# A change to a kernel

A Trainium2 kernel in raw Bass. Each change is traced through the code before it is run; then its result is given, and at the end why.

## The kernel

This version passes the check below. Parts that the changes do not touch are left out, as marked.

~~~python
from contextlib import ExitStack
import concourse.bass as bass
from concourse import mybir
F32 = mybir.dt.float32
F32R = mybir.dt.float32r
I32 = mybir.dt.int32
U32 = mybir.dt.uint32
ALU = mybir.AluOpType
ACT = mybir.ActivationFunctionType
AX = mybir.AxisListType
P = 128
LN_EPS = 1e-5
# ... lines 13 to 28 left out
def fill_numbers(B):
    at, count = {}, {"X": 0, "Y": 0}
    for i in range(-2, B + 1):
        for step, bank in ORDER:
# ... lines 33 to 36 left out
def wait_apart(eng, w, sem, count):
    if isinstance(count, int):
        eng.wait_ge(sem, count)
        return
    eng.compute_val(count)
    eng.wait_ge(w["sem"], w["n"])
    eng.wait_ge(sem, count)
def attention(nc, ctx, w, io):
    B, S, D = io["x"].shape
# ... lines 46 to 50 left out
    def number(step, i, back=0):
# ... lines 52 to 57 left out
        for back in (0, 1):
# ... lines 59 to 62 left out
    def sb(name, shape, dt=F32):
        return ctx.enter_context(nc.sbuf_tensor(name, shape, dt))
    def sem(name):
        return ctx.enter_context(nc.semaphore(name))
# ... lines 67 to 111 left out
    psX = ctx.enter_context(nc.psum_tensor("psX", [P, 512], F32))
    psY = ctx.enter_context(nc.psum_tensor("psY", [P, 512], F32))
# ... lines 114 to 118 left out
        sem(n) for n in ("xb_ready", "rstd1_ready", "x1b_ready", "rstd2_ready", "x2_stored"))
    negmax_ready, shift_ready, rsum_ready = sem("negmax_ready"), sem("shift_ready"), sem("rsum_ready")
    t1_ready, st1_ready, mv1_ready, ve1_ready, x1_ready = (
        sem(n) for n in ("t1_ready", "st1_ready", "mv1_ready", "ve1_ready", "x1_ready"))
    t2_ready, st2_ready, mv2_ready, ve2_ready, x2_ready = (
        sem(n) for n in ("t2_ready", "st2_ready", "mv2_ready", "ve2_ready", "x2_ready"))
# ... lines 125 to 139 left out
    def _(sp):
        for dst, src in w["loads"]:
            sp.dma_start(dst, src).then_inc(w["sem"], 16)
        def one(i, p, steps):
            later = not isinstance(i, int) or i > -2
            if "qk1" in steps:
                if later:
                    sp.wait_ge(filled["Y"], number("v1", i, 1))
                sp.dma_start(xTb[:], io["xT"][:, bass.ds((i + 2) * S, S)]).then_inc(xT_in, 16)
                if later:
                    sp.wait_ge(xb_ready, i + 2)
                sp.dma_start(xrow[:], x_t[bass.ds(i + 2, 1)].rearrange("b p t d -> p (b t) d")).then_inc(xrow_in, 16)
            if isinstance(i, int) and i == 0:
                sp.wait_ge(w["empty_ready"], 3)
                for dst, src in w["background"]:
                    sp.dma_start(dst, src).then_inc(w["background_in"], 16)
            if "k2" in steps:
                if not isinstance(i, int) or i > -1:
                    sp.wait_ge(filled["Y"], number("v2", i, 1))
                sp.dma_start(ctxb[:], io["ctxT"][:, bass.ds((i + 1) * SC, SC)]).then_inc(ctx_in, 16)
                q = 1 - p
                for n in (number("k2", i), number("q2", i), 64 * (i + 1), 16 * (i + 2), CH * i):
                    sp.compute_val(n)
                if not isinstance(i, int) or i >= 0:
                    sp.wait_ge(kst_in, 64 * (i + 1))
                    sp.wait_ge(qrep_in, 64 * (i + 1))
                sp.wait_ge(taken["Y"], number("k2", i))
                sp.dma_start(kd.rearrange("c p s -> p c s"), ksplit[:].bitcast(F32)).then_inc(kd_in, 16)
                sp.wait_ge(taken["X"], number("q2", i))
                sp.dma_start(qd.rearrange("c p s -> p c s"), qsplit[:].bitcast(F32)).then_inc(qd_in, 16)
                sp.wait_ge(kd_in, 16 * (i + 2))
                if not isinstance(i, int) or i >= 1:
                    sp.wait_ge(scores_done, CH * i)
                for c in range(4):
                    sp.dma_start(kst[32 * c:32 * c + 32, q].bitcast(F32),
                                 kd[c % 2].rearrange("(g r) s -> r g s", g=G)).then_inc(kst_in, 16)
                sp.wait_ge(qd_in, 16 * (i + 2))
                if not isinstance(i, int) or i >= 0:
                    sp.wait_ge(qst_ready, i + 1)
                for c in range(4):
                    sp.dma_start(qrep[32 * c:32 * c + 32],
                                 qd[c // 2].rearrange("(g r) s -> r g s", g=G)).then_inc(qrep_in, 16)
        rounds(sp, one)
    @block.tensor
    def _(pe):
        def mm(out_, l, r, start=True, stop=True, **k):
            return nc.tensor.matmul(out_, l, r, start=start, stop=stop, **k)
# ... lines 187 to 216 left out
                    last = nc.tensor.transpose(bank[:, n * P:(n + 1) * P], x1[:, n, :], w["ident"])
# ... lines 218 to 236 left out
                    last = nc.tensor.transpose(bank[:, g * P:(g + 1) * P], oS[:, g, n * P:(n + 1) * P], w["ident"])
# ... lines 238 to 240 left out
                    last = nc.tensor.transpose(bank[:, n * P:(n + 1) * P], att[:, n].rearrange("p h e -> p (h e)"), w["ident"])
# ... lines 242 to 248 left out
                    last = nc.tensor.transpose(bank[:, n * P:(n + 1) * P], x2s[:, n, :], w["ident"])
# ... lines 250 to 265 left out
        def times_v(i, p, c):
# ... lines 267 to 270 left out
            for j in range(J):
                last = mm(psO[32 * j:32 * j + 32, g, :], vaug[:, p, kt, G * g + j, :], p2[:, c % NP2, j * S:(j + 1) * S],
                          start=kt == 0, stop=kt == KT - 1, tile_position=(0, 32 * j), skip_group_check=True)
            last.then_inc(pv_done, 1)
        def one(i, p, steps):
            cross = not isinstance(i, int) or 0 <= i < B
            for c in range(CH):
                if cross and c + 1 < CH:
                    scores(i, p, c + 1)
                if cross and c == CH - 1 and "k2" in steps:
                    scores(i + 1, 1 - p, 0)
                for name, _ in SLOTS.get(c, ()):
                    if name in steps:
                        step(name, i, p)
                if cross:
                    times_v(i, p, c)
            if isinstance(i, int) and i == -1:
                scores(0, 0, 0)
        pe.wait_ge(w["sem"], w["n"])
        pe.wait_ge(heads_ready, 1)
        pe.wait_ge(vaug_cleared, 2)
        rounds(pe, one)
    @block.scalar
    def _(act):
        def one(i, p, steps):
            cross = not isinstance(i, int) or 0 <= i < B
            for c in range(CH):
                if cross:
                    act.wait_ge(scores_done, CH * i + c + 1)
                    if c >= NP2 or not isinstance(i, int) or i > 0:
                        act.wait_ge(pv_done, CH * i + c + 1 - NP2)
                    nc.scalar.activation(p2[:, c % NP2, :], psS[:, c % 2, :], ACT.Exp, scale=SCALE,
                                         bias=-CEILING).then_inc(probs_ready, 1)
                if c == 3 and "qk1" in steps:
                    act.wait_ge(filled["X"], number("qk1", i))
                    nc.scalar.activation(qkT1[:, 0, :], psX[:, 0:S], ACT.Identity, bias=w["bcol"][:, 0:1])
                    nc.scalar.activation(qkT1[:, 1, :], psX[:, S:2 * S], ACT.Identity,
                                         bias=w["bcol"][:, 1:2]).then_inc(taken["X"], 1)
                if c == 7 and "s1" in steps:
                    act.wait_ge(shift_ready, i + 3)
                    for n in range(QT):
                        last = nc.scalar.activation(p1[:, n, :], psY[:, n * S:(n + 1) * S], ACT.Exp, scale=SCALE,
                                                    bias=shift1[:, n:n + 1], accum_out=sum1[:, n:n + 1])
                    last.then_inc(taken["Y"], 1)
        act.wait_ge(w["sem"], w["n"])
        rounds(act, one)
    @block.vector
    def _(dve):
        V = nc.vector
# ... lines 320 to 324 left out
        def split(name, i, dst, n, bias, high_ready):
            bank = read(name, i)
            V.tensor_scalar(dst[:, 0, :], bank[:, 0:n], bias, None, ALU.add).then_inc(high_ready, 1)
            dve.wait_ge(high_ready, i + 2)
            took(name, V.scalar_tensor_tensor(dst[:, 1, :], bank[:, 0:n], bias, dst[:, 0, :].bitcast(F32),
                                              ALU.add, ALU.subtract))
        def statistics(src, src_ready, st, st_ready, mv, mv_ready, ve, ve_ready, count):
            dve.wait_ge(src_ready, count)
            for n in range(QT):
                last = V.bn_stats(st[:, n, :], src[:, n, :])
            last.then_inc(st_ready, 1)
            wait_apart(dve, w, st_ready, count)
            for n in range(QT):
                last = V.bn_aggr(mv[:, n, :], st[:, n, :])
            last.then_inc(mv_ready, 1)
            dve.wait_ge(mv_ready, count)
            V.tensor_scalar(ve[:], mv[:, :, 1], LN_EPS, None, ALU.add).then_inc(ve_ready, 1)
        def outputs(half, count):
            dve.wait_ge(pv_done, count)
            V.tensor_copy(oS[:, 2 * half:2 * half + 2], psO[:, 2 * half:2 * half + 2]).then_inc(o_taken, 1)
        def step(name, i, p):
            if name == "k2":
                if not isinstance(i, int) or i >= 0:
# ... lines 348 to 350 left out
            elif name == "q2":
                if not isinstance(i, int) or i >= 0:
# ... lines 353 to 355 left out
            elif name in ("T0", "T1"):
# ... lines 357 to 360 left out
                took(name, V.tensor_tensor(att[:, n], T[:, :, 0:E], rden[:, n, :].unsqueeze(2).broadcast_to([P, H, E]), ALU.mult))
            elif name == "v2":
                if not isinstance(i, int) or i > 0:
                    dve.wait_ge(pv_done, CH * i)
                bank = read(name, i)
                took(name, V.tensor_tensor(vaug[:, 1 - p, :, :, 0:E], bank[:].rearrange("p (t h e) -> p t h e", t=KT, h=H),
                                           w["bv2"][:].rearrange("p (h e) -> p h e", h=H).unsqueeze(1).broadcast_to([P, KT, H, E]),
                                           ALU.add))
            elif name == "aT":
                took(name, V.tensor_copy(aT[:], read(name, i)[:, 0:S]))
            elif name == "v1":
                took(name, V.tensor_tensor(v1[:], read(name, i)[:, 0:QT * D].rearrange("p (t d) -> p t d", t=QT),
                                           w["bv1"][:].unsqueeze(1).broadcast_to([P, QT, D]), ALU.add))
            elif name == "y2":
                bank = read(name, i)
                dve.wait_ge(x1b_ready, i)
                V.tensor_tensor(t2[:], bank[:, 0:QT * D].rearrange("p (t d) -> p t d", t=QT), x1b_of(i - 1), ALU.add).then_inc(t2_ready, 1)
# ... lines 378 to 380 left out
            elif name == "s1":
# ... lines 382 to 385 left out
                V.tensor_scalar(shift1[:], negmax1[:], SCALE, None, ALU.mult).then_inc(shift_ready, 1)
            elif name == "nq":
                took(name, V.tensor_reduce(w["qnorm"][:, bass.ds(i + 1, 1)], read(name, i)[:, 0:S], AX.X, ALU.max))
            elif name == "nk":
                took(name, V.tensor_reduce(w["knorm"][:, bass.ds(i + 1, 1)], read(name, i)[:], AX.X, ALU.max))
# ... lines 391 to 398 left out
            elif name == "y1":
# ... lines 400 to 402 left out
                for n in range(QT):
                    last = V.scalar_tensor_tensor(t1[:, n, :], bank[:, n * D:(n + 1) * D], rsum1[:, n:n + 1], xb[:, n, :],
                                                  ALU.mult, ALU.add)
# ... lines 406 to 409 left out
            elif name == "lg":
                took(name, V.tensor_copy(w["logits"][:, bass.ds(QT * (i - 1), QT), :],
                                         read(name, i)[:, 0:8 * QT].rearrange("p (t e) -> p t e", t=QT)))
            elif name == "x1T":
                dve.wait_ge(rstd1_ready, i + 3)
                if not isinstance(i, int) or i > -2:
                    dve.wait_ge(x1b_ready, i + 2)
                for n in range(QT):
                    last = V.tensor_scalar(x1[:, n, :], t1[:, n, :], mv1[:, n, 0:1], rstd1[:, n:n + 1], ALU.subtract, ALU.mult)
                last.then_inc(x1_ready, 1)
                took(name, V.tensor_copy(x1T_of(i + 2), read(name, i)[:, 0:S]))
        def x1b_of(b):
            return w["x1b"][:, bass.ds(b, 1)].rearrange("p b t d -> p (b t) d")
        def one(i, p, steps):
            cross = not isinstance(i, int) or 0 <= i < B
            if not isinstance(i, int) or i >= 1:
                outputs(1, CH * i)
            for c in range(CH):
                for name, _ in SLOTS.get(c, ()):
                    if name in steps and name != "qk1":
                        step(name, i, p)
                if c == 6 and "y2" in steps:
                    dve.wait_ge(rstd2_ready, i)
                    if not isinstance(i, int) or i >= 2:
                        dve.wait_ge(x2_stored, i - 1)
                    for n in range(QT):
                        last = V.tensor_scalar(x2s[:, n, :], t2[:, n, :], mv2[:, n, 0:1], rstd2[:, n:n + 1], ALU.subtract, ALU.mult)
                    last.then_inc(x2_ready, 1)
                if c == 9 and cross:
                    outputs(0, CH * i + 8)
        dve.wait_ge(w["sem"], w["n"])
        V.tensor_copy(w["heads"][:], w["same_head"]).then_inc(heads_ready, 1)
        rounds(dve, one)
    @block.gpsimd
    def _(pool):
        Q = nc.gpsimd
        def one(i, p, steps):
            if "qk1" in steps:
                pool.wait_ge(xrow_in, 16 * (i + 3))
                if not isinstance(i, int) or i > -2:
                    pool.wait_ge(t1_ready, i + 2)
                Q.tensor_tensor(xb[:], xrow[:], w["bo1"][:].unsqueeze(1).broadcast_to([P, QT, D]), ALU.add).then_inc(xb_ready, 1)
            if "k2" in steps:
                if not isinstance(i, int) or i >= 0:
                    pool.wait_ge(filled["X"], number("nk", i, 1))
                pool.wait_ge(khigh_ready, i + 2)
                Q.tensor_tensor(sk[:], ksplit[:, 0, :].bitcast(F32), ksplit[:, 0, :].bitcast(F32), ALU.mult).then_inc(sk_ready, 1)
                pool.wait_ge(qhigh_ready, i + 2)
                Q.tensor_tensor(sq[:], qsplit[:, 0, :].bitcast(F32), qsplit[:, 0, :].bitcast(F32), ALU.mult).then_inc(sq_ready, 1)
            if "y2" in steps:
                pool.wait_ge(ve2_ready, i)
                Q.tensor_tensor(rstd2[:], ve2[:], half[:], ALU.pow).then_inc(rstd2_ready, 1)
            if "k2" in steps:
                pool.wait_ge(qrep_in, 64 * (i + 2))
                if not isinstance(i, int) or i >= 1:
                    wait_apart(pool, w, scores_done, CH * i)
                for j in range(J):
                    last = Q.tensor_scalar(qst[:, 1 - p, :, j, :], qrep[:], w["place"][:, j:j + 1], 1.0, ALU.mult, ALU.mult)
                last.then_inc(qst_ready, 1)
            if "y2" in steps:
                pool.wait_ge(x2_ready, i)
                Q.tensor_copy(w["x2"][:, bass.ds(QT * (i - 1), QT), 0:D], x2s[:]).then_inc(x2_stored, 1)
            if "qk1" in steps:
                pool.wait_ge(ve1_ready, i + 3)
                Q.tensor_tensor(rstd1[:], ve1[:], half[:], ALU.pow).then_inc(rstd1_ready, 1)
                pool.wait_ge(x1_ready, i + 3)
                Q.tensor_tensor(x1b_of(i + 2), x1[:], w["bo2"][:].unsqueeze(1).broadcast_to([P, QT, D]), ALU.add).then_inc(x1b_ready, 1)
        def x1b_of(b):
            return w["x1b"][:, bass.ds(b, 1)].rearrange("p b t d -> p (b t) d")
        Q.memset(vaug[:, :, :, :, E:32], 0.0).then_inc(vaug_cleared, 1)
        pool.wait_ge(vaug_cleared, 1)
        Q.memset(vaug[:, :, :, :, E:E + 1], 1.0).then_inc(vaug_cleared, 1)
        Q.memset(half[:], -0.5)
        Q.memset(w["empty"][:, 0:D], 0.0).then_inc(w["empty_ready"], 1)
        Q.memset(w["empty"][:, D:D + 4].bitcast(I32), B * S).then_inc(w["empty_ready"], 1)
        Q.iota(w["x2"][:, :, D:D + 4].bitcast(I32), [[P, B * QT], [0, 4]], base=0, channel_multiplier=1).then_inc(w["empty_ready"], 1)
        pool.wait_ge(w["sem"], w["n"])
        rounds(pool, one)
        pool.wait_ge(x2_stored, B)
def exact_attention(nc, ctx, w, io):
    B, S, D = io["x"].shape
# ... lines 491 to 493 left out
    def sb(name, shape, dt=F32):
        return ctx.enter_context(nc.sbuf_tensor(name, shape, dt))
    def sem(name):
        return ctx.enter_context(nc.semaphore("e_" + name))
# ... lines 498 to 527 left out
    psX = ctx.enter_context(nc.psum_tensor("e_psX", [P, 512], F32))
    psY = ctx.enter_context(nc.psum_tensor("e_psY", [P, 512], F32))
# ... lines 530 to 537 left out
        sem(n) for n in ("max_scores_done", "maximum_taken", "scores_done", "probs_ready", "pv_done"))
    o_taken, ve2_ready, rstd2_ready, x2_ready, step_done = (
        sem(n) for n in ("o_taken", "ve2_ready", "rstd2_ready", "x2_ready", "dve_step_done"))
    CLEARED = 5
    def for_batches(eng, one):
        eng.wait_ge(decided, 1)
        flag = eng.value_load(unbounded[0:1, 0:1], min_val=0, max_val=1)
        with eng.If(flag > 0):
            with eng.Fori(0, B) as b:
                eng.wait_ge(start, b + CLEARED)
                one(b)
    block = ctx.enter_context(nc.Block())
    @block.sync
    def _(sp):
        def one(b):
            sp.dma_start(ctxb[:], io["ctxT"][:, bass.ds(b * SC, SC)]).then_inc(ctx_in, 16)
            sp.wait_ge(took["k2"], b + 1)
            sp.dma_start(kd.rearrange("c p s -> p c s"), ksplit[:].bitcast(F32)).then_inc(kd_in, 16)
            sp.wait_ge(took["q2"], b + 1)
            sp.dma_start(qd.rearrange("c p s -> p c s"), qsplit[:].bitcast(F32)).then_inc(qd_in, 16)
            sp.wait_ge(kd_in, 16 * (b + 1))
            for c, part in enumerate((0, 1, 0)):
                sp.dma_start(kst[32 * c:32 * c + 32].bitcast(F32), kd[part].rearrange("(g r) s -> r g s", g=G)).then_inc(kst_in, 16)
            sp.wait_ge(qd_in, 16 * (b + 1))
            for c, part in enumerate((0, 0, 1)):
                for j in range(J):
                    r = 32 * c + E * j
                    sp.dma_start(qst[r:r + E, :, j, :].bitcast(F32),
                                 qd[part].rearrange("(g r) s -> r g s", g=G)[E * j:E * j + E]).then_inc(qst_in, 16)
            sp.wait_ge(took["mT"], b + 1)
            sp.dma_start(md, msplit[:].bitcast(F32)).then_inc(md_in, 16)
            sp.wait_ge(md_in, 16 * (b + 1))
            for j in range(J):
                r = 96 + E * j
                sp.dma_start(qst[r:r + 2, :, j, :].bitcast(F32),
                             md[G * j:G * j + G].rearrange("g r s -> r g s")).then_inc(mst_in, 16)
        for_batches(sp, one)
    @block.tensor
    def _(pe):
        def mm(out_, l, r, start_=True, stop=True, **k):
            return nc.tensor.matmul(out_, l, r, start=start_, stop=stop, **k)
        pe.wait_ge(worst_ready, 1)
        nc.tensor.transpose(psX[0:1, 0:P], worst[:], w["ident"]).then_inc(worst_turned, 1)
        def one(b):
            x1T_b = w["x1T"][:, bass.ds(b, 1)].rearrange("p b s -> p (b s)")
            pe.wait_ge(ctx_in, 16 * (b + 1))
            mm(psY[:], w["wk2"][:], ctxb[:]).then_inc(done["k2"], 1)
            mm(psX[:, 0:S], w["wq2"][:], x1T_b).then_inc(done["q2"], 1)
            pe.wait_ge(took["q2"], b + 1)
            for t in range(KT):
                last = mm(psX[:, t * D:(t + 1) * D], ctxb[:, t * P:(t + 1) * P], w["wv2"][:])
# ... lines 589 to 593 left out
            for n in range(MAXIMA):
# ... lines 595 to 597 left out
                mm((psY, psX)[n % 2][:], qst[0:96, g, j, t * P:(t + 1) * P], kst[0:96, g, :]).then_inc(max_done, 1)
            pe.wait_ge(max_taken, MAXIMA * (b + 1))
            for t in range(QT):
                last = nc.tensor.transpose(psY[0:H, t * P:(t + 1) * P], m2[:, t].rearrange("p j g -> p (j g)"), w["ident"])
            last.then_inc(done["mT"], 1)
            pe.wait_ge(mst_in, 64 * (b + 1))
            for c in range(CHUNKS):
# ... lines 605 to 607 left out
                for jj in range(J // 2):
                    last = mm(psS[:, c % 2, jj * 2 * S:(jj + 1) * 2 * S], kst[:, g, kt * P:(kt + 1) * P], qst[:, g, 2 * jj:2 * jj + 2, :])
                last.then_inc(scores_done, 1)
                pe.wait_ge(probs_ready, CHUNKS * b + c + 1)
                for j in range(J):
                    last = mm(psO[32 * j:32 * j + 32, g, :], vaug[:, kt, G * g + j, :], p2[:, c % 2, j * S:(j + 1) * S],
# ... lines 614 to 616 left out
            for n, (name, bank) in enumerate((("T0", psX), ("T1", psY))):
                for g in range(G):
                    last = nc.tensor.transpose(bank[:, g * P:(g + 1) * P], oS[:, g, n * P:(n + 1) * P], w["ident"])
                last.then_inc(done[name], 1)
            pe.wait_ge(took["T1"], b + 1)
            for n in range(QT):
                last = nc.tensor.transpose(psX[:, n * P:(n + 1) * P], att[:, n].rearrange("p h e -> p (h e)"), w["ident"])
            last.then_inc(done["aT"], 1)
            pe.wait_ge(took["aT"], b + 1)
            for n in range(QT):
                last = mm(psY[:, n * D:(n + 1) * D], aT[:, n * P:(n + 1) * P], w["wo2"][:])
            last.then_inc(done["y2"], 1)
            pe.wait_ge(x2_ready, b + 1)
            for n in range(QT):
                last = nc.tensor.transpose(psX[:, n * P:(n + 1) * P], x2s[:, n, :], w["ident"])
            last.then_inc(done["x2T"], 1)
            pe.wait_ge(took["x2T"], b + 1)
            for n in range(QT):
                last = mm(psY[:, 8 * n:8 * n + 8], x2T[:, n * P:(n + 1) * P], w["router"][:])
            last.then_inc(done["lg"], 1)
        for_batches(pe, one)
    @block.scalar
    def _(act):
        def one(b):
            for c in range(CHUNKS):
                if c >= 2:
                    act.wait_ge(pv_done, CHUNKS * b + c - 1)
                act.wait_ge(scores_done, CHUNKS * b + c + 1)
                nc.scalar.activation(p2[:, c % 2, :], psS[:, c % 2, :], ACT.Exp, scale=SCALE).then_inc(probs_ready, 1)
        for_batches(act, one)
    @block.vector
    def _(dve):
        V = nc.vector
        V.tensor_tensor(prod[:], w["qnorm"][:], w["knorm"][:], ALU.mult).then_inc(step_done, 1)
# ... lines 651 to 655 left out
        V.tensor_reduce(worst_all[:], psX[0:1, 0:P], AX.X, ALU.max).then_inc(step_done, 1)
# ... lines 657 to 659 left out
        def one(b):
# ... lines 661 to 668 left out
            def split(name, dst, bank, n, bias):
                read(name, bank)
                link(V.tensor_scalar(dst[:, 0, :], bank[:, 0:n], bias, None, ALU.add))
                V.scalar_tensor_tensor(dst[:, 1, :], bank[:, 0:n], bias, dst[:, 0, :].bitcast(F32),
                                       ALU.add, ALU.subtract).then_inc(took[name], 1)
            split("k2", ksplit, psY, SC, w["bcol"][:, 3:4])
            split("q2", qsplit, psX, S, w["bcol"][:, 2:3])
            V.tensor_tensor(vaug[:, :, :, 0:E], read("v2", psX)[:].rearrange("p (t h e) -> p t h e", t=KT, h=H),
                            w["bv2"][:].rearrange("p (h e) -> p h e", h=H).unsqueeze(1).broadcast_to([P, KT, H, E]),
                            ALU.add).then_inc(took["v2"], 1)
            for n in range(MAXIMA):
                g, j, t = n // (J * QT), n // QT % J, n % QT
                dve.wait_ge(max_done, MAXIMA * b + n + 1)
                V.tensor_reduce(m2[:, t, j, g:g + 1], (psY, psX)[n % 2][:], AX.X, ALU.max).then_inc(max_taken, 1)
            read("mT", psY)
            link(V.tensor_scalar(msplit[:, 0, :], psY[0:H, 0:S], -1.0, None, ALU.mult))
            V.scalar_tensor_tensor(msplit[:, 1, :], psY[0:H, 0:S], -1.0, msplit[:, 0, :].bitcast(F32),
                                   ALU.mult, ALU.subtract).then_inc(took["mT"], 1)
            dve.wait_ge(pv_done, CHUNKS * (b + 1))
            V.tensor_copy(oS[:], psO[:]).then_inc(o_taken, 1)
            for n, (name, bank) in enumerate((("T0", psX), ("T1", psY))):
                T = read(name, bank)[:].rearrange("p (h c) -> p h c", c=32)
                link(V.reciprocal(rden[:, n, :], T[:, :, E]))
                V.tensor_tensor(att[:, n], T[:, :, 0:E], rden[:, n, :].unsqueeze(2).broadcast_to([P, H, E]),
                                ALU.mult).then_inc(took[name], 1)
            V.tensor_copy(aT[:], read("aT", psX)[:, 0:S]).then_inc(took["aT"], 1)
            link(V.tensor_tensor(t2[:], read("y2", psY)[:, 0:QT * D].rearrange("p (t d) -> p t d", t=QT),
                                 w["x1b"][:, bass.ds(b, 1)].rearrange("p b t d -> p (b t) d"), ALU.add))
            for n in range(QT):
                last = V.bn_stats(st2[:, n, :], t2[:, n, :])
            link(last)
            for n in range(QT):
                last = V.bn_aggr(mv2[:, n, :], st2[:, n, :])
            link(last)
            V.tensor_scalar(ve2[:], mv2[:, :, 1], LN_EPS, None, ALU.add).then_inc(ve2_ready, 1)
            dve.wait_ge(rstd2_ready, b + 1)
            for n in range(QT):
                last = V.tensor_scalar(x2s[:, n, :], t2[:, n, :], mv2[:, n, 0:1], rstd2[:, n:n + 1], ALU.subtract, ALU.mult)
            last.then_inc(x2_ready, 1)
            dve.wait_ge(x2_ready, b + 1)
            link(V.tensor_copy(w["x2"][:, bass.ds(QT * b, QT), 0:D], x2s[:]))
            V.tensor_copy(x2T[:], read("x2T", psX)[:, 0:S]).then_inc(took["x2T"], 1)
            link(V.tensor_copy(w["logits"][:, bass.ds(QT * b, QT), :],
                               read("lg", psY)[:, 0:8 * QT].rearrange("p (t e) -> p t e", t=QT)))
            assert links[0] == LINKS
            dve.sem_inc(start, 1)
        for_batches(dve, one)
    @block.gpsimd
    def _(pool):
        Q = nc.gpsimd
        Q.memset(vaug[:, :, :, E:32], 0.0).then_inc(vaug_cleared, 1)
        pool.wait_ge(vaug_cleared, 1)
        Q.memset(vaug[:, :, :, E:E + 1], 1.0).then_inc(start, 1)
        Q.memset(half[:], -0.5).then_inc(start, 2)
        def one(b):
            pool.wait_ge(ve2_ready, b + 1)
            Q.tensor_tensor(rstd2[:], ve2[:], half[:], ALU.pow).then_inc(rstd2_ready, 1)
        for_batches(pool, one)
def experts(nc, ctx, w, io):
    out = io["out"].rearrange("b s d -> (b s) d")
    NTOK, D = out.shape
    NT, NE, F = NTOK // P, w["logits"].shape[2], w["gu"].shape[2] // 2
    NS = w["slots"].shape[0] // P
    FC = w["down"].shape[2]
    tail = F - (FC - 1) * P
    def sb(name, shape, dt=F32):
        return ctx.enter_context(nc.sbuf_tensor(name, shape, dt))
    def sem(name):
        return ctx.enter_context(nc.semaphore(name))
    top = sb("top", [P, NT])
    is_top = sb("is_top", [P, NT, NE])
    rank = sb("rank", [P, NT, NE])
    first = sb("first", [P, NT])
    chosen = sb("chosen", [P, NT, NE])
    total = sb("total", [P, NE, NT])
    upto = sb("upto", [P, NE, NT])
    before = sb("before", [P, NE, NT])
    over = sb("over", [P, NE, NT])
    tiles = sb("tiles", [P, NE])
    ends = sb("ends", [P, NE])
    base = sb("base", [P, NE])
    local = sb("local", [P, NT, NE])
    place = sb("slot_all", [P, NT, NE])
    mine = sb("slot_mine", [P, NT, NE])
    slot_f = sb("slot_f", [P, NT])
    slot = sb("slot", [P, NT], U32)
# ... lines 755 to 761 stand in the diff
    hidT = sb("hidT", [P, 2, FC, P])
    t3 = sb("t3", [P, 2, D])
    st3 = sb("st3", [P, 2, 6])
# ... lines 765 to 771 stand in the diff
    psU = ctx.enter_context(nc.psum_tensor("psU", [P, 2, 512], F32))
    psH = ctx.enter_context(nc.psum_tensor("psH", [P, 512], F32))
# ... lines 774 to 801 stand in the diff
        steps = [0]
        def link(ins):
            steps[0] += 1
            ins.then_inc(routed, 1)
            dve.wait_ge(routed, steps[0])
        def by_expert(a):
            return a.unsqueeze(1).broadcast_to([P, NT, NE])
        V.memset(hid[:], 0.0).then_inc(hid_cleared, 1)
        link(V.tensor_reduce(top[:], w["logits"][:], AX.X, ALU.max))
        link(V.tensor_tensor(is_top[:], w["logits"][:], top[:].unsqueeze(2).broadcast_to([P, NT, NE]), ALU.is_equal))
        link(V.tensor_tensor(rank[:], is_top[:], by_expert(c["rank"]), ALU.mult))
        link(V.tensor_reduce(first[:], rank[:], AX.X, ALU.max))
        V.tensor_tensor(chosen[:], rank[:], first[:].unsqueeze(2).broadcast_to([P, NT, NE]), ALU.is_equal).then_inc(chosen_ready, 1)
        dve.wait_ge(counted, 1)
        link(V.tensor_copy(total[:], psU[:, 0, 0:NT * NE].rearrange("p (t e) -> p e t", t=NT)))
        flat = lambda a: a.rearrange("p e t -> p (e t)")
        link(V.tensor_tensor_scan(flat(upto[:]), c["within"], flat(total[:]), 0.0, ALU.mult, ALU.add))
        link(V.tensor_tensor(before[:], upto[:], total[:], ALU.subtract))
        link(V.tensor_tensor(over[:], upto[:, :, NT - 1:NT].broadcast_to([P, NE, NT]),
                             c["steps"].unsqueeze(1).broadcast_to([P, NE, NT]), ALU.is_gt))
        link(V.tensor_reduce(tiles[:], over[:], AX.X, ALU.add))
        link(V.tensor_tensor_scan(ends[:], c["ones8"], tiles[:], 0.0, ALU.mult, ALU.add))
        link(V.tensor_tensor(base[:], ends[:], tiles[:], ALU.subtract))
        link(V.tensor_tensor(local[:], psG[:, 0, 0:NT * NE].rearrange("p (t e) -> p t e", t=NT),
                             before[:].rearrange("p e t -> p t e"), ALU.add))
        link(V.scalar_tensor_tensor(place[:], by_expert(base[:]), float(P), local[:], ALU.mult, ALU.add))
        link(V.tensor_tensor(mine[:], place[:], chosen[:], ALU.mult))
        link(V.tensor_reduce(slot_f[:], mine[:], AX.X, ALU.add))
        V.tensor_copy(slot[:], slot_f[:]).then_inc(slot_ready, 1)
        link(V.tensor_tensor(past[:], ends[:].unsqueeze(1).broadcast_to([P, NS, NE]),
# ... lines 832 to 857 stand in the diff
            return nc.tensor.matmul(out_, l, r, start=start, stop=stop)
        pe.wait_ge(chosen_ready, 1)
        one_hot = chosen[:].rearrange("p t e -> p (t e)")
        mm(psG[:, 0, 0:NT * NE], c["earlier"], one_hot)
# ... lines 862 to 918 stand in the diff
        pool.wait_ge(half_set, 1)
        pool.wait_ge(slot_ready, 1)
        pool.wait_ge(w["background_in"], 16 * len(w["background"]))
# ... lines 922 to 937 stand in the diff
    NT = B * S // P
    NE, F = down.shape[0], down.shape[1]
    NS = NT + NE - 1
    io = {"x": x, "xT": xT, "ctxT": ctxT, "out": out}
    with ExitStack() as whole:
        def sb(name, shape, dt=F32):
            return whole.enter_context(nc.sbuf_tensor(name, shape, dt))
        w = {"wqk1": sb("wqk1", [P, 2, D]), "bcol": sb("bcol", [P, 4]), "heads": sb("heads", [P, P], F32R),
             "shape_consts": sb("shape_consts_sb", [P, shape_consts.shape[1]]), "router": sb("router", [P, NE])}
        for n in ("wv1", "wo1", "wq2", "wk2", "wv2", "wo2", "bv1", "bv2", "bo1", "bo2"):
            w[n] = sb(n + "_sb", [P, D])
        cs = w["shape_consts"]
        at = [0]
        def const(n):
            at[0] += n
            return cs[:, at[0] - n:at[0]]
        w["ident"], w["same_head"], w["place"] = const(P), const(P), const(J)
        w["route_consts"] = {"earlier": const(P), "ones": const(P), "within": const(NE * NT), "rank": const(NE),
                             "ones8": const(NE), "steps": const(NT), "tile": const(NS)}
        assert at[0] == shape_consts.shape[1]
        w["qnorm"], w["knorm"] = sb("qnorm", [P, B]), sb("knorm", [P, B])
        w["x1b"] = sb("x1b", [P, B, S // P, D])
        w["x1T"] = sb("x1T", [P, B, S])
        w["logits"] = sb("logits", [P, NT, NE])
        w["x2"] = sb("x2", [P, NT, D + 4])
        w["empty"] = sb("empty", [P, D + 4])
        w["gu"] = sb("gu", [P, NE, 2 * F])
        w["down"] = sb("down_sb", [P, NE, -(-F // P), D])
        w["slots"] = nc.dram_tensor("slots", [NS * P, D + 4], F32).ap()
        loads = [(w["wqk1"][:, 0], Wq1), (w["wqk1"][:, 1], Wk1), (cs[:], shape_consts)]
        loads += [(w["bcol"][:, n:n + 1], b.rearrange("(p a) -> p a", a=1)) for n, b in enumerate((bq1, bk1, bq2, bk2))]
        loads += [(w[n][:], a) for n, a in (("wv1", Wv1), ("wo1", Wo1), ("wq2", Wq2), ("wk2", Wk2), ("wv2", Wv2), ("wo2", Wo2))]
        loads += [(w[n][:], b.rearrange("(a p) -> a p", a=1).broadcast_to([P, D]))
                  for n, b in (("bv1", bv1), ("bv2", bv2), ("bo1", bo1), ("bo2", bo2))]
        loads += [(w["router"][:], routerT)]
        w["loads"], w["n"] = loads, 16 * len(loads)
        whole_tiles = F // P * P
        w["background"] = [(w["gu"][:], gate_up)]
        w["background"] += [(w["down"][:, :, n, :], down[:, n * P:(n + 1) * P, :].rearrange("e k n -> k e n")) for n in range(F // P)]
        w["background"] += [(w["down"][0:F - whole_tiles, :, F // P, :], down[:, whole_tiles:, :].rearrange("e k n -> k e n")),
                            (w["slots"].rearrange("(s p) c -> p s c", p=P), w["empty"][:].unsqueeze(1).broadcast_to([P, NS, D + 4]))]
        w["sem"] = whole.enter_context(nc.semaphore("weights_in"))
# ... lines 980 to 987 left out
def _laid_out(x, ctx_1024, **inputs):
    import numpy as np
    plain = np.ascontiguousarray
    B, S, D = x.shape
    NE, F, _ = inputs["L0_ffn_gate_w"].shape
    NT = B * S // P
# ... lines 994 to 999 left out
    gate_up = np.concatenate([inputs["L0_ffn_gate_w"], inputs["L0_ffn_up_w"]], axis=1)
    out["gate_up"] = plain(gate_up.transpose(2, 0, 1))
    out["down"] = plain(inputs["L0_ffn_down_w"].transpose(0, 2, 1))
    p = np.arange(P)
    parts_ = [
# ... lines 1005 to 1009 left out
        np.tile(np.arange(NE * NT) % NT != 0, (P, 1)),
        np.tile(np.arange(NE, 0, -1), (P, 1)),
        np.ones((P, NE)),
        np.tile(np.arange(NT) * P, (P, 1)),
        np.tile(np.arange(NT + NE - 1), (P, 1)),
    ]
    out["shape_consts"] = np.concatenate([a.astype(np.float32) for a in parts_], axis=1)
# ... lines 1017 to 1029 left out
~~~

## The check

Each version is built for the chip and then run in the instruction-level simulator with its race detector on. The run must end, and the outputs must be finite and agree with the reference within bounds. A version can fail by a data race, a semaphore race, a deadlock, NaN or inf, wrong values, a read of memory that it has not written, or a refusal by the build. The simulator fills memory that was never written with NaN and refuses most reads of bytes that still belong to an earlier tile.

## Change 1, to the kernel above

~~~diff
--- before.py
+++ after.py
@@ -755,7 +755,7 @@
     past = sb("past", [P, NS, NE])
     expert_f = sb("expert_f", [P, NS])
     expert = sb("expert", [P, NS], I32)
-    xs = sb("xs", [P, 2, D + 4])
+    xs = sb("xs", [P, NS, D + 4])
     xsT = sb("xsT", [P, 2, P])
     silu = sb("silu", [P, 2, F])
     hid = sb("hid", [P, 2, FC * P])
@@ -765,7 +765,7 @@
     mv3 = sb("mv3", [P, 2, 2])
     ve3 = sb("ve3", [P, 2])
     rstd3 = sb("rstd3", [P, 2])
-    y3 = sb("y3", [P, 2, D])
+    y3 = sb("y3", [P, NS, D])
     half3 = sb("half3", [P, 1])
     psX = ctx.enter_context(nc.psum_tensor("psXs", [P, 512], F32))
     psG = ctx.enter_context(nc.psum_tensor("psG", [P, 2, 512], F32))
@@ -774,28 +774,29 @@
     psY = ctx.enter_context(nc.psum_tensor("psYs", [P, 2, 512], F32))
     routed, chosen_ready, counted = sem("routed"), sem("chosen_ready"), sem("counted")
     slot_ready, expert_ready, scattered = sem("slot_ready"), sem("expert_ready"), sem("scattered")
-    xs_in = [sem("even_tile_in"), sem("odd_tile_in")]
+    first_xs_in, rest_xs_in, stored = sem("first_tiles_in"), sem("other_tiles_in"), sem("rows_stored")
     xT_done, xT_taken, gu_done, silu_ready = (sem(n) for n in ("xs_turned", "xsT_ready", "gu_done", "silu_ready"))
     hid_ready, hT_done, hT_taken, y_done, t3_ready = (sem(n) for n in ("hid_ready", "hid_turned", "hidT_ready", "y_done", "t3_ready"))
     st3_ready, mv3_ready, ve3_ready, rstd3_ready, y3_ready = (
         sem(n) for n in ("st3_ready", "mv3_ready", "ve3_ready", "rstd3_ready", "y3_ready"))
-    stored = [sem("even_stored"), sem("odd_stored")]
     hid_cleared, half_set = sem("hid_cleared"), sem("half_set")
     c = w["route_consts"]
     block = ctx.enter_context(nc.Block())
-    tile_rows = w["slots"].rearrange("(s p) c -> s p c", p=P)
-    def pairs(eng, one, n, lead):
-        loops = (n - lead - 2) // 2
-        for s in range(lead):
-            one(s, s % 2, s // 2)
+    tile_rows = w["slots"].rearrange("(s p) c -> p s c", p=P)
+    LEAD = 4
+    def pipeline(eng, one):
+        loops = (NS - 1 - LEAD) // 2
+        for s in range(LEAD):
+            one(s, s % 2)
         with eng.Fori(0, loops) as r:
             for k in range(2):
-                one(lead + k + 2 * r, k, lead // 2 + r)
-        for s in range(lead + 2 * loops, n):
-            one(s, s % 2, s // 2)
-    def at_least(eng, s, low, sem_, count):
-        if not isinstance(s, int) or s >= low:
-            eng.wait_ge(sem_, count)
+                one(LEAD + k + 2 * r, k)
+        for s in range(LEAD + 2 * loops, NS + 3):
+            one(s, s % 2)
+    def inside(s, back):
+        return not isinstance(s, int) or 0 <= s - back < NS
+    def of(tiles, s):
+        return tiles[:, bass.ds(s, 1)].rearrange("p s c -> p (s c)")
     @block.vector
     def _(dve):
         V = nc.vector
@@ -832,26 +833,26 @@
                              c["tile"].unsqueeze(2).broadcast_to([P, NS, NE]), ALU.is_le))
         link(V.tensor_reduce(expert_f[:], past[:], AX.X, ALU.add))
         V.tensor_scalar(expert[:], expert_f[:], float(NE - 1), None, ALU.min).then_inc(expert_ready, 1)
-        def one(s, p, h):
-            dve.wait_ge(silu_ready, s + 1)
-            at_least(dve, s, 2, hT_done, s - 1)
-            V.tensor_tensor(hid[:, p, 0:F], silu[:, p, :], psU[:, p, 0:F], ALU.mult).then_inc(hid_ready, 1)
-            if not isinstance(s, int) or s >= 1:
-                finish(s - 1, 1 - p, h - 1 + p)
-        def finish(s, p, h):
-            dve.wait_ge(y_done, s + 1)
-            V.tensor_tensor(t3[:, p], psY[:, p, 0:D], xs[:, p, 0:D], ALU.add).then_inc(t3_ready, 1)
-            dve.wait_ge(t3_ready, s + 1)
-            V.bn_stats(st3[:, p], t3[:, p]).then_inc(st3_ready, 1)
-            wait_apart(dve, w, st3_ready, s + 1)
-            V.bn_aggr(mv3[:, p], st3[:, p]).then_inc(mv3_ready, 1)
-            dve.wait_ge(mv3_ready, s + 1)
-            V.tensor_scalar(ve3[:, p:p + 1], mv3[:, p, 1:2], LN_EPS, None, ALU.add).then_inc(ve3_ready, 1)
-            dve.wait_ge(rstd3_ready, s + 1)
-            at_least(dve, s, 2, stored[p], 16 * h)
-            V.tensor_scalar(y3[:, p], t3[:, p], mv3[:, p, 0:1], rstd3[:, p:p + 1], ALU.subtract, ALU.mult).then_inc(y3_ready, 1)
-        pairs(dve, one, NS, 2)
-        finish(NS - 1, (NS - 1) % 2, (NS - 1) // 2)
+        def one(s, p):
+            if inside(s, 0):
+                dve.wait_ge(silu_ready, s + 1)
+                if inside(s, 2):
+                    dve.wait_ge(hT_done, s - 1)
+                V.tensor_tensor(hid[:, p, 0:F], silu[:, p, :], psU[:, p, 0:F], ALU.mult).then_inc(hid_ready, 1)
+            if inside(s, 3):
+                dve.wait_ge(rstd3_ready, s - 2)
+                V.tensor_scalar(of(y3, s - 3), t3[:, 1 - p], mv3[:, 1 - p, 0:1], rstd3[:, 1 - p:2 - p],
+                                ALU.subtract, ALU.mult).then_inc(y3_ready, 1)
+            if inside(s, 2):
+                dve.wait_ge(y_done, s - 1)
+                V.tensor_tensor(t3[:, p], psY[:, p, 0:D], of(xs, s - 2)[:, 0:D], ALU.add).then_inc(t3_ready, 1)
+                dve.wait_ge(t3_ready, s - 1)
+                V.bn_stats(st3[:, p], t3[:, p]).then_inc(st3_ready, 1)
+                wait_apart(dve, w, st3_ready, s - 1)
+                V.bn_aggr(mv3[:, p], st3[:, p]).then_inc(mv3_ready, 1)
+                dve.wait_ge(mv3_ready, s - 1)
+                V.tensor_scalar(ve3[:, p:p + 1], mv3[:, p, 1:2], LN_EPS, None, ALU.add).then_inc(ve3_ready, 1)
+        pipeline(dve, one)
     @block.tensor
     def _(pe):
         def mm(out_, l, r, start=True, stop=True):
@@ -862,57 +863,70 @@
         mm(psU[:, 0, 0:NT * NE], c["ones"], one_hot).then_inc(counted, 1)
         pe.wait_ge(expert_ready, 1)
         pe.wait_ge(w["background_in"], 16 * len(w["background"]))
-        def turn(s, p, h):
-            pe.wait_ge(xs_in[p], 16 * (h + 1))
-            at_least(pe, s, 1, xT_taken, s)
-            nc.tensor.transpose(psX[:, 0:P], xs[:, p, 0:D], w["ident"]).then_inc(xT_done, 1)
-        def down(s, p, e):
-            for n in range(FC):
-                k = P if n < FC - 1 else tail
-                last = mm(psY[:, p, 0:D], hidT[0:k, p, n, :], w["down"][0:k, bass.ds(e, 1), n, :].rearrange("k e n -> k (e n)"),
-                          start=n == 0, stop=n == FC - 1)
-            last.then_inc(y_done, 1)
-        def one(s, p, h):
-            e = pe.value_load(expert[0:1, bass.ds(s, 1)], min_val=0, max_val=NE - 1)
-            pe.wait_ge(xT_taken, s + 1)
-            at_least(pe, s, 2, hid_ready, s - 1)
-            for n, bank in ((0, psG), (1, psU)):
-                last = mm(bank[:, p, 0:F], xsT[:, p, :], w["gu"][:, bass.ds(e, 1), n * F:(n + 1) * F].rearrange("k e n -> k (e n)"))
-            last.then_inc(gu_done, 1)
-            if not isinstance(s, int) or s + 1 < NS:
-                turn(s + 1, 1 - p, h + p)
-            pe.wait_ge(hid_ready, s + 1)
-            at_least(pe, s, 1, hT_taken, s)
-            if isinstance(s, int) and s == 0:
-                pe.wait_ge(hid_cleared, 1)
-            for n in range(FC):
-                last = nc.tensor.transpose(psH[:, n * P:(n + 1) * P], hid[:, p, n * P:(n + 1) * P], w["ident"])
-            last.then_inc(hT_done, 1)
-            pe.wait_ge(hT_taken, s + 1)
-            at_least(pe, s, 2, t3_ready, s - 1)
-            down(s, p, e)
-        turn(0, 0, 0)
-        pairs(pe, one, NS, 2)
+        def turn(s):
+            if not isinstance(s, int) or s >= LEAD:
+                pe.wait_ge(rest_xs_in, 16)
+            else:
+                pe.wait_ge(first_xs_in, 16)
+            nc.tensor.transpose(psX[:, 0:P], of(xs, s)[:, 0:D], w["ident"]).then_inc(xT_done, 1)
+        def one(s, p):
+            if inside(s, 0):
+                e = pe.value_load(expert[0:1, bass.ds(s, 1)], min_val=0, max_val=NE - 1)
+                pe.wait_ge(xT_taken, s + 1)
+                if inside(s, 2):
+                    pe.wait_ge(hid_ready, s - 1)
+                for n, bank in ((0, psG), (1, psU)):
+                    last = mm(bank[:, p, 0:F], xsT[:, p, :], w["gu"][:, bass.ds(e, 1), n * F:(n + 1) * F].rearrange("k e n -> k (e n)"))
+                last.then_inc(gu_done, 1)
+            if inside(s, -1):
+                turn(s + 1)
+            if inside(s, 2):
+                e = pe.value_load(expert[0:1, bass.ds(s - 2, 1)], min_val=0, max_val=NE - 1)
+                pe.wait_ge(hT_taken, s - 1)
+                if inside(s, 4):
+                    pe.wait_ge(t3_ready, s - 3)
+                for n in range(FC):
+                    k = P if n < FC - 1 else tail
+                    last = mm(psY[:, p, 0:D], hidT[0:k, p, n, :], w["down"][0:k, bass.ds(e, 1), n, :].rearrange("k e n -> k (e n)"),
+                              start=n == 0, stop=n == FC - 1)
+                last.then_inc(y_done, 1)
+            if inside(s, 1):
+                pe.wait_ge(hid_ready, s)
+                if inside(s, 2):
+                    pe.wait_ge(hT_taken, s - 1)
+                for n in range(FC):
+                    last = nc.tensor.transpose(psH[:, n * P:(n + 1) * P], hid[:, 1 - p, n * P:(n + 1) * P], w["ident"])
+                last.then_inc(hT_done, 1)
+        pe.wait_ge(hid_cleared, 1)
+        turn(0)
+        pipeline(pe, one)
     @block.scalar
     def _(act):
-        def one(s, p, h):
+        def turned(s, p):
             act.wait_ge(xT_done, s + 1)
-            at_least(act, s, 2, gu_done, s - 1)
+            if inside(s, 2):
+                act.wait_ge(gu_done, s - 1)
             nc.scalar.activation(xsT[:, p, :], psX[:, 0:P], ACT.Identity).then_inc(xT_taken, 1)
-            act.wait_ge(gu_done, s + 1)
-            at_least(act, s, 2, hid_ready, s - 1)
-            nc.scalar.activation(silu[:, p, :], psG[:, p, 0:F], ACT.Silu).then_inc(silu_ready, 1)
-            act.wait_ge(hT_done, s + 1)
-            at_least(act, s, 2, y_done, s - 1)
-            nc.scalar.activation(hidT[:, p].rearrange("p n t -> p (n t)"), psH[:, 0:FC * P], ACT.Identity).then_inc(hT_taken, 1)
-        pairs(act, one, NS, 2)
+        def one(s, p):
+            if inside(s, 0):
+                act.wait_ge(gu_done, s + 1)
+                if inside(s, 2):
+                    act.wait_ge(hid_ready, s - 1)
+                nc.scalar.activation(silu[:, p, :], psG[:, p, 0:F], ACT.Silu).then_inc(silu_ready, 1)
+            if inside(s, -1):
+                turned(s + 1, 1 - p)
+            if inside(s, 1):
+                act.wait_ge(hT_done, s)
+                if inside(s, 3):
+                    act.wait_ge(y_done, s - 2)
+                nc.scalar.activation(hidT[:, 1 - p].rearrange("p n t -> p (n t)"), psH[:, 0:FC * P], ACT.Identity).then_inc(hT_taken, 1)
+        turned(0, 0)
+        pipeline(act, one)
     @block.sync
     def _(sp):
-        def one(s, p, h):
-            at_least(sp, s, 2, stored[p], 16 * h)
-            sp.dma_start(xs[:, p], tile_rows[bass.ds(s, 1)].rearrange("s p c -> p (s c)")).then_inc(xs_in[p], 16)
         sp.wait_ge(scattered, 16 * NT)
-        pairs(sp, one, NS, 2)
+        sp.dma_start(xs[:, 0:LEAD], tile_rows[:, 0:LEAD]).then_inc(first_xs_in, 16)
+        sp.dma_start(xs[:, LEAD:], tile_rows[:, LEAD:]).then_inc(rest_xs_in, 16)
     @block.gpsimd
     def _(pool):
         nc.gpsimd.memset(half3[:], -0.5).then_inc(half_set, 1)
@@ -922,16 +936,17 @@
         for t in range(NT):
             nc.gpsimd.indirect_dma_start(out=w["slots"], out_offset=bass.IndirectOffsetOnAxis(ap=slot[:, t:t + 1], axis=0),
                                          in_=w["x2"][:, t, :], in_offset=None).then_inc(scattered, 16)
-        def one(s, p, h):
-            pool.wait_ge(ve3_ready, s + 1)
-            nc.gpsimd.tensor_tensor(rstd3[:, p:p + 1], ve3[:, p:p + 1], half3[:], ALU.pow).then_inc(rstd3_ready, 1)
-            wait_apart(pool, w, y3_ready, s + 1)
-            nc.gpsimd.indirect_dma_start(out=out, out_offset=bass.IndirectOffsetOnAxis(ap=xs[:, p, D:D + 1].bitcast(U32), axis=0),
-                                         in_=y3[:, p, :], in_offset=None, bounds_check=NTOK - 1,
-                                         oob_is_err=False).then_inc(stored[p], 16)
-        pairs(pool, one, NS, 2)
-        for p in range(2):
-            pool.wait_ge(stored[p], 16 * ((NS + 1 - p) // 2))
+        def one(s, p):
+            if inside(s, 2):
+                pool.wait_ge(ve3_ready, s - 1)
+                nc.gpsimd.tensor_tensor(rstd3[:, p:p + 1], ve3[:, p:p + 1], half3[:], ALU.pow).then_inc(rstd3_ready, 1)
+            if inside(s, 3):
+                wait_apart(pool, w, y3_ready, s - 2)
+                nc.gpsimd.indirect_dma_start(out=out, out_offset=bass.IndirectOffsetOnAxis(ap=of(xs, s - 3)[:, D:D + 1].bitcast(U32), axis=0),
+                                             in_=of(y3, s - 3), in_offset=None, bounds_check=NTOK - 1,
+                                             oob_is_err=False).then_inc(stored, 16)
+        pipeline(pool, one)
+        pool.wait_ge(stored, 16 * NS)
 def decoder_layer(nc, x, xT, ctxT, Wq1, bq1, Wk1, bk1, Wv1, bv1, Wo1, bo1, Wq2, bq2, Wk2, bk2, Wv2, bv2, Wo2, bo2,
                   routerT, gate_up, down, shape_consts, out):
     B, S, D = x.shape
~~~

### Trace

1. The diff, in its order:
 - `xs` and `y3` grow from 2 slots to NS.
 - The per-parity `xs_in` and `stored` become `first_xs_in`, `rest_xs_in` and one `stored`.
 - `tile_rows` becomes `p s c`. `pairs` becomes `pipeline` with LEAD 4, a tail up to NS + 2, and the helpers `inside` and `of`.
 - Vector: `hid` of tile s, then `y3` of s-3, then `t3`, `st3`, `mv3`, `ve3` of s-2.
 - Tensor: gate/up of s, `turn(s + 1)`, down of s-2 with a second `value_load`, transpose of `hid` of s-1.
 - Scalar: silu of s, `xsT` of s+1, `hidT` of s-1.
 - Sync: two bulk loads into `xs`.
 - Gpsimd: pow of s-2, row scatter of s-3, and one final wait.

2. Loop bounds. NS = NT + NE - 1; take NT = 32, NE = 8 as an example, so NS = 39. Then `loops` = (39-1-4)//2 = 17, the dynamic s covers 4..37, and the tail covers 38..41. With NS = 40, `loops` is 17 again and the tail is 38..42. `inside` answers True for every dynamic s. Is that right at both ends? The lowest s = 4 gives s-4 = 0. The highest is at most NS-2, so s+1 is at most NS-1. The tail ends at NS+2, where only `inside(s, 3)` holds (tile NS-1). Parity holds because LEAD is even. Every tile passes each stage once.

3. Space. Per partition the growth is (NS-2) * (528 + 512) bytes, about 38 KB at NS = 39 with D = 128. The total depends on left-out lines and unprinted shapes. The printed persistent tensors (`gu`, `down`, `x2`, `x1b`, `x1T`) come to roughly 85 KB for plausible shapes. This phase alone has 1+2+2+1+2 = 8 PSUM banks, so the earlier phases' PSUM must already be released; their SBUF is requested through the same kind of `ctx`. About 208 KiB is usable, so no shortage shows.

4. Bulk loads. `sp.wait_ge(scattered, 16 * NT)` is the full count for the NT scatters, and those follow the `background_in` wait that covers the fill of `slots`. Both loads write disjoint ranges of `xs`, each on its own semaphore, waited at 16. The page on DMA warns against two transfers sharing one semaphore at an intermediate count; that does not occur here. Shapes are [128, 4, 132] and [128, NS-4, 132] on both sides, with partitions in dim 0.

5. Who waits for `rest_xs_in`? `turn(4)` is called from static s = 3, takes `s >= LEAD`, and waits for it. Dynamic calls also take that branch. `turn(0..3)` use `first_xs_in`. Vector's read of tile s-2 waits `y_done >= s-1`; that matmul follows the same tile's turn on the tensor queue, where the Trainium skill (TensorE page) states that MATMULs start and complete in program order. The gpsimd read of `xs` column D follows `y3_ready`, downstream of `y_done`.

6. Tensor writes against readers, tile t = s:
 - `psX`: `turn(s + 1)` follows `pe.wait_ge(xT_taken, s + 1)`, so tile s has been copied out.
 - `psG[p]`, `psU[p]`: `hid_ready >= s-1` means tile s-2 has passed silu and multiply. At s = 0, bank 0's routing results were read before `expert_ready`.
 - `psY[p]` for tile s-2: `t3_ready >= s-3` covers tile s-4. Trip s = 4 waits for 1, tile 0. The condition `inside(s, 4)` also holds at s = NS+1.
 - `psH` for tile s-1: `hT_taken >= s-1` covers tile s-2. `hid[1-p]` is covered by `hid_ready >= s`. The padding columns are covered by `pe.wait_ge(hid_cleared, 1)`, which now stands before the first turn.
 These close every bank-sharing question between two engines.

7. Scalar writes. `turned(s+1)` writes `xsT[1-p]`, last read for tile s-1; inside `turned` the argument t gives `gu_done >= t-1`, which is tile t-2. Silu of s waits `hid_ready >= s-1`. `hidT[1-p]` for tile s-1 waits `y_done >= s-2`, tile s-3, the previous tile in that half. At s = 3 that is 1, correct. At s = NS the wait is NS-2, also correct.

8. Vector. Normalising tile s-3 reads `t3[1-p]` and `mv3[1-p]`, and (s-3)%2 = 1-p. Could these be stale, with writer and reader on one engine? `rstd3_ready >= s-2` comes from gpsimd after `ve3_ready >= s-2`, and `ve3` was issued after waits on `t3_ready` and `mv3_ready`. So completion is established. The next write of `t3[1-p]` is in trip s+1, on the same in-order queue behind further waited instructions. `hid[p]` waits `hT_done >= s-1`, tile s-2 transposed.

9. `ve3[p]` is rewritten in trip s for tile s-2. Its old reader, pow of s-4, is covered by `rstd3_ready >= s-3`, waited in trip s-1. `rstd3[p]` is rewritten by pow of s-2; its old reader, the normalise of s-4, signalled `y3_ready` s-3, which gpsimd waited in its trip s-1. In trip 4 this is `y3_ready >= 1` from trip 3, which closes it.

10. `y3` now has a slot per tile. Removing the `stored[p]` wait exposes nothing, because no slot is written twice, and `xs` is never reloaded. The shared `stored` is waited only at 16 * NS, the total, so no partial count is relied on. In the static trips NS..NS+2 gpsimd scatters tiles NS-3..NS-1, giving NS in all.

11. Can the order deadlock? Trip 0: the tensor queue turns 0, scalar copies it in `turned(0, 0)`, gate/up 0 runs, turn 1 runs; scalar does silu 0 and copy 1; vector does `hid` 0. Trip 1: gate/up 1, turn 2, transpose of hid 0 with `hid_ready >= 1`; scalar does silu 1, copy 2, `hidT` 0. Trip 2: gate/up 2 needs `hid_ready >= 1`, down 0 needs `hT_taken >= 1`, then hid 1. Vector trip 2 does `hid` 2 with `hT_done >= 1`, then tile 0's sum. Trip 3: vector's normalise 0 needs pow 0 from gpsimd trip 2, which needs `ve3` from vector trip 2. At general s, down(s-2) needs scalar trip s-1, which needs tensor trip s-1; the `t3_ready` it needs comes from vector trip s-2. Every wait points to an earlier trip or an earlier stage of the same trip. Last trip NS+2: the last pow came in gpsimd trip NS+1, so normalise NS-1 proceeds.

12. New operand forms. `of(tiles, s)` slices at a register offset and flattens, the form `x1b_of` already has. The second `value_load` at `s - 2` uses the right tile's expert. A register-held offset now appears in the indirect DMA's index operand and in `in_`, static before. Alignment is sound (4-byte elements) and `wait_apart` computes its count first. The Trainium skill does not say whether a dynamic index operand is accepted, and the builder is not printed. This remains the residual doubt, beside register pressure.

13. Weighing: no race, bad count or cycle was found. The riskiest new access is the unguarded `y3`/`xs` use three tiles back, closed by `dve.wait_ge(rstd3_ready, s - 2)`, `wait_apart(pool, w, y3_ready, s - 2)` and one slot per tile. The forecast is a pass, with a build refusal over space or the dynamic index operand as the main alternative.

Verdict before the run: it passes the check (chance of passing: 85 in 100).

### Result

The version was refused by the build.

~~~text
AssertionError: a register-held lhsT / LDWEIGHTS address is not supported with float32 operands
  line 902, in _: pipeline(pe, one)
  line 793, in pipeline: one(LEAD + k + 2 * r, k)
  line 882, in one: turn(s + 1)
  line 871, in turn: nc.tensor.transpose(psX[:, 0:P], of(xs, s)[:, 0:D], w["ident"]).then_inc(xT_done, 1)
~~~

## Trying a fix

The message refuses a float32 stationary operand whose address sits in a register. The call is `one(LEAD + k + 2 * r, k)`, so `turn(s + 1)` receives a loop value, and `of(xs, s)` slices with `bass.ds(s, 1)`. A transpose computes `in_.T @ identity`, so its `in_` is the stationary side. The change set this off by replacing `xs[:, p, 0:D]`, static by parity, with `of(xs, s)[:, 0:D]`. Gate/up and down keep `xsT[:, p, :]` and `hidT[0:k, p, n, :]` stationary and hold only the moving `gu` and `down` by register, so they need nothing. A repair needs a static source for the transpose. A gpsimd copy into a two-slot `xs_pair` supplies it, keeping the bulk loads and the pipeline. The copy of tile t must wait for its load and for transpose t-2, and `turn` for the copy.

~~~diff
--- before.py
+++ after.py
@@ -757,4 +757,5 @@
     expert = sb("expert", [P, NS], I32)
     xs = sb("xs", [P, NS, D + 4])
+    xs_pair = sb("xs_pair", [P, 2, D])
     xsT = sb("xsT", [P, 2, P])
     silu = sb("silu", [P, 2, F])
@@ -776,4 +777,5 @@
     slot_ready, expert_ready, scattered = sem("slot_ready"), sem("expert_ready"), sem("scattered")
     first_xs_in, rest_xs_in, stored = sem("first_tiles_in"), sem("other_tiles_in"), sem("rows_stored")
+    pair_ready = sem("pair_ready")
     xT_done, xT_taken, gu_done, silu_ready = (sem(n) for n in ("xs_turned", "xsT_ready", "gu_done", "silu_ready"))
     hid_ready, hT_done, hT_taken, y_done, t3_ready = (sem(n) for n in ("hid_ready", "hid_turned", "hidT_ready", "y_done", "t3_ready"))
@@ -864,10 +866,7 @@
         pe.wait_ge(expert_ready, 1)
         pe.wait_ge(w["background_in"], 16 * len(w["background"]))
-        def turn(s):
-            if not isinstance(s, int) or s >= LEAD:
-                pe.wait_ge(rest_xs_in, 16)
-            else:
-                pe.wait_ge(first_xs_in, 16)
-            nc.tensor.transpose(psX[:, 0:P], of(xs, s)[:, 0:D], w["ident"]).then_inc(xT_done, 1)
+        def turn(s, p):
+            pe.wait_ge(pair_ready, s + 1)
+            nc.tensor.transpose(psX[:, 0:P], xs_pair[:, p, :], w["ident"]).then_inc(xT_done, 1)
         def one(s, p):
             if inside(s, 0):
@@ -880,5 +879,5 @@
                 last.then_inc(gu_done, 1)
             if inside(s, -1):
-                turn(s + 1)
+                turn(s + 1, 1 - p)
             if inside(s, 2):
                 e = pe.value_load(expert[0:1, bass.ds(s - 2, 1)], min_val=0, max_val=NE - 1)
@@ -899,5 +898,5 @@
                 last.then_inc(hT_done, 1)
         pe.wait_ge(hid_cleared, 1)
-        turn(0)
+        turn(0, 0)
         pipeline(pe, one)
     @block.scalar
@@ -937,5 +936,15 @@
             nc.gpsimd.indirect_dma_start(out=w["slots"], out_offset=bass.IndirectOffsetOnAxis(ap=slot[:, t:t + 1], axis=0),
                                          in_=w["x2"][:, t, :], in_offset=None).then_inc(scattered, 16)
+        def fetch(s, p):
+            if not isinstance(s, int) or s >= LEAD:
+                pool.wait_ge(rest_xs_in, 16)
+            else:
+                pool.wait_ge(first_xs_in, 16)
+            if inside(s, 2):
+                pool.wait_ge(xT_done, s - 1)
+            nc.gpsimd.tensor_copy(xs_pair[:, p, :], of(xs, s)[:, 0:D]).then_inc(pair_ready, 1)
         def one(s, p):
+            if inside(s, -1):
+                fetch(s + 1, 1 - p)
             if inside(s, 2):
                 pool.wait_ge(ve3_ready, s - 1)
@@ -946,4 +955,5 @@
                                              in_=of(y3, s - 3), in_offset=None, bounds_check=NTOK - 1,
                                              oob_is_err=False).then_inc(stored, 16)
+        fetch(0, 0)
         pipeline(pool, one)
         pool.wait_ge(stored, 16 * NS)
~~~

Every transpose now reads a static half of `xs_pair`. `xT_done >= t-1` frees that half, and `pair_ready >= t+1` fills it. The copy for s+1 stands before gpsimd's `ve3_ready` wait of trip s, which depends on `turn(s + 1)`, so no cycle closes. Vector inherits the load order through `pair_ready` and `y_done`. Space grows by 2 * D * 4 bytes per partition. The main risk is a refusal that the first one hid: the register-held operands of the indirect DMA. Chance of passing: 77 in 100.

The patched version was refused by the build.

~~~text
AssertionError: assertion failed: matches!(offset_elem, ArgumentEnum::PhysicalAccessPattern(_) |
ArgumentEnum::BassSymbolicTensorAccessPattern(_))
  line 929, in experts: @block.gpsimd
  line 958, in _: pipeline(pool, one)
  line 795, in pipeline: one(LEAD + k + 2 * r, k)
  line 954, in one: nc.gpsimd.indirect_dma_start(out=out, out_offset=bass.IndirectOffsetOnAxis(ap=of(xs, s - 3)[:, D:D + 1].bitcast(U32), axis=0),
~~~

### A second try, on top of the first

The first refusal is gone: the build now passes the tensor block and stops in the gpsimd block, at a fault the first one hid. Step 12 of the trace named this operand as its residual doubt. The message demands a plain access pattern for the offset operand, and `one(LEAD + k + 2 * r, k)` hands it a loop value: `of(xs, s - 3)[:, D:D + 1]` is a `bass.ds` slice at a register, where the old `xs[:, p, D:D + 1]` was static by parity. The lead's static trip 3 scatters tile 0 by the same line and was accepted, for `pipeline` builds it before the loop. A repair must give the index a fixed address. Copying it into two reused slots would bring back completion waits; writing out the gpsimd trips alone makes s an integer, with a slot per tile kept.

~~~diff
--- before.py
+++ after.py
@@ -956,5 +956,6 @@
                                              oob_is_err=False).then_inc(stored, 16)
         fetch(0, 0)
-        pipeline(pool, one)
+        for s in range(NS + 3):
+            one(s, s % 2)
         pool.wait_ge(stored, 16 * NS)
 def decoder_layer(nc, x, xT, ctxT, Wq1, bq1, Wk1, bk1, Wv1, bv1, Wo1, bo1, Wq2, bq2, Wk2, bk2, Wv2, bv2, Wo2, bo2,
~~~

The gpsimd trips still run s from 0 to NS + 2, as lead, loop and tail did, with the same parity, waits and increments. `inside` now tests each integer exactly, so NS copies, NS pows and NS scatters remain and `stored` ends at 16 * NS. The other engines keep their loops. The index and `in_` are both static. The cost is a longer gpsimd stream. What remains is a race or wrong value that no run has yet reached, which weighs moderately. Chance of passing: 84 in 100.

The patched version passed the check.

The run confirms both cures for the check, and nothing was run on a chip. The patch gives up gpsimd's runtime loop and adds a copy per tile, which ties each `turn` to gpsimd's order. Scalar or Vector might make that copy instead; neither was run. Whether `in_` may be register-held was not tested alone. "Every transpose now reads a static half of `xs_pair`" is false: those of `hid` read `hid`. The waits of the gpsimd trips are also not wholly the same: with an integer count `wait_apart` leaves out its wait on `w["sem"]`, which gpsimd had already made in `attention`.

## Why change 1 failed

The Trainium skill's TensorE page gives a transpose as `out = in.T @ identity` and a matmul as `lhsT.T @ rhs`, so the turned tile is the stationary operand. The first message supplies the rule against holding its address in a register when it is float32. The second names no register, but the same line was accepted in static trip 3 and refused in the loop, so an indirect DMA's offset operand may not be such an address either. Before the change both lines took `xs[:, p, ...]` with `p` a Python integer even inside the loop.

On a chip. The build refuses this version, so no program exists and nothing reaches a chip.

The trace in hindsight. Step 12 was half right. Its doubt about the scatter's dynamic index was borne out by the second refusal, yet it was weighed as a residual. The other half went wrong: it passed `of(tiles, s)` as "the form `x1b_of` already has". But in the printed lines `x1b_of` feeds only Vector and Pool instructions; it never stands there as a TensorE stationary operand. A form was cleared without asking which operand of which engine receives it. Step 13 followed it: it named the `y3`/`xs` use three tiles back as the riskiest new access and forecast a pass, while the transpose's input was not weighed at all.

In the expert phase before the change, the first operand after the output has a fixed address in each matmul and transpose, while `bass.ds(e, 1)`, like `x1T_b` in the printed lines of `exact_attention`, stands only in `rhs`. That contrast marked `of(xs, s)[:, 0:D]` as a new kind of operand. Steps 5 and 6 visited `turn` but checked only its waits. Their counts, recounted, hold, as do those of steps 2, 7 and 9.

To carry over. When a tile index that was a Python integer becomes a loop register, list each instruction that takes the tile and ask which operand it is. This builder refuses a register-held lhsT address with float32 operands, and a transpose's input is that operand. It also refuses a register-held slice as the offset operand of an indirect DMA.
